# GpSimd gather loops of the two graph convolutions: a small scratch fill issued ahead of each indirect row gather

A Trainium2 kernel in raw Bass, reviewed for correctness before it was run.

## The reference

~~~python
import numpy as np
import jax
import jax.numpy as jnp
def _softmax(x, axis=-1):
    return jax.nn.softmax(x, axis=axis)
def _gelu(x):
    return jax.nn.gelu(x, approximate=True)
def _silu(x):
    return jax.nn.silu(x)
def _sigmoid(x):
    return jax.nn.sigmoid(x)
def _layernorm(x, axis=-1, eps=1e-05):
    m = jnp.mean(x, axis=axis, keepdims=True)
    v = jnp.var(x, axis=axis, keepdims=True)
    return (x - m) / jnp.sqrt(v + eps)
def _scatter_add(tgt, idx, src, axis=0):
    return tgt.at[idx].add(src)
def _segment_sum(src, seg, n):
    return jax.ops.segment_sum(src, seg, n)
kernel_name = 'mk_gnn_ffn_d2_gnn_r8_d787f3'
def setup_inputs(seed: int=0):
    np.random.seed(seed)
    _w = jnp.asarray
    def _rec_inputs():
        import jax
        import jax.numpy as jnp
        _gk = jax.random.key(seed)
        x = -0.0003713 + 1 * jax.random.normal(jax.random.fold_in(_gk, 1), (6250, 256), jnp.float32)
        _s = jax.random.randint(jax.random.fold_in(_gk, 2), (50000,), 0, 6250, jnp.int32)
        _d = jax.random.randint(jax.random.fold_in(_gk, 3), (50000,), 0, 6250, jnp.int32)
        _loop = jnp.arange(6250, dtype=jnp.int32)
        src = jnp.concatenate([_s, _d, _loop])
        dst = jnp.concatenate([_d, _s, _loop])
        _o = jnp.argsort(dst, stable=True)
        src = src[_o]
        dst = dst[_o]
        edge_weight = -7.32377e-05 + 0.176746 * jax.random.normal(jax.random.fold_in(_gk, 12), (106250,), jnp.float32)
        return (x, src, dst, edge_weight)
    x, src, dst, edge_weight = _rec_inputs()
    def _L0_gnn_setup():
        import jax, jax.numpy as jnp
        import numpy as np
        N_NODES = 6250
        NNZ = 200000
        D_FEAT = 256
        key = jax.random.key(seed)
        k_x, k_v, k_r, k_c = jax.random.split(key, 4)
        x = jax.random.normal(k_x, (N_NODES, D_FEAT), dtype=jnp.float32)
        std = 1.0 / np.sqrt(NNZ / N_NODES)
        values = jax.random.normal(k_v, (NNZ,), dtype=jnp.float32) * std
        row = jax.random.randint(k_r, (NNZ,), 0, N_NODES, dtype=jnp.int64)
        col = jax.random.randint(k_c, (NNZ,), 0, N_NODES, dtype=jnp.int64)
        return {'x': x, 'values': values, 'row': row, 'col': col}
    _L0_gnn_all = _L0_gnn_setup()
    _L0_gnn_in = {k: v for k, v in _L0_gnn_all.items() if k in ()}
    del _L0_gnn_all
    def _L0_ffn_setup():
        import jax, jax.numpy as jnp
        import numpy as np
        TOP_K = 2
        LN_EPS = 1e-05
        key = jax.random.key(seed)
        ks = jax.random.split(key, 8)
        B, S, D, E, H = (16, 1024, 256, 8, 1024)
        x = jax.random.normal(ks[0], (B, S, D), dtype=jnp.float32)
        Wr = jax.random.normal(ks[1], (D, E), dtype=jnp.float32) * 0.1
        br = jnp.zeros((E,), dtype=jnp.float32)
        ln_g = jnp.ones((E, D), dtype=jnp.float32)
        ln_b = jnp.zeros((E, D), dtype=jnp.float32)
        W1 = jax.random.normal(ks[2], (E, D, H), dtype=jnp.float32) * (1.0 / np.sqrt(D))
        b1 = jnp.zeros((E, H), dtype=jnp.float32)
        W2 = jax.random.normal(ks[3], (E, H, D), dtype=jnp.float32) * (1.0 / np.sqrt(H))
        b2 = jnp.zeros((E, D), dtype=jnp.float32)
        return {'x': x, 'Wr': Wr, 'br': br, 'ln_g': ln_g, 'ln_b': ln_b, 'W1': W1, 'b1': b1, 'W2': W2, 'b2': b2}
    _L0_ffn_all = _L0_ffn_setup()
    _L0_ffn_in = {k: v for k, v in _L0_ffn_all.items() if k in ('Wr', 'br', 'ln_g', 'ln_b', 'W1', 'b1', 'W2', 'b2')}
    del _L0_ffn_all
    def _L1_gnn_setup():
        import jax, jax.numpy as jnp
        import numpy as np
        N = 6250
        E = 200000
        D = 256
        H = 256
        EPS = 1e-05
        def _gcn_conv(x, src, dst, W, b):
            ones = jnp.ones((src.shape[0],), x.dtype)
            deg_out = jnp.maximum(jax.ops.segment_sum(ones, src, num_segments=N), 1.0)
            deg_in = jnp.maximum(jax.ops.segment_sum(ones, dst, num_segments=N), 1.0)
            h = x * (deg_out ** (-0.5))[:, None]
            h = h @ W
            m = jax.ops.segment_sum(h[src], dst, num_segments=N)
            return m * (deg_in ** (-0.5))[:, None] + b
        def _layer_norm(h, gamma, beta):
            mu = jnp.mean(h, axis=-1, keepdims=True)
            var = jnp.mean(jnp.square(h - mu), axis=-1, keepdims=True)
            return (h - mu) * jax.lax.rsqrt(var + EPS) * gamma + beta
        key = jax.random.key(seed)
        ks = jax.random.split(key, 9)
        x = jax.random.normal(ks[0], (N, D), jnp.float32)
        src = jax.random.randint(ks[1], (E,), 0, N)
        dst = jax.random.randint(ks[2], (E,), 0, N)
        W1 = jax.random.normal(ks[3], (D, H), jnp.float32) / np.sqrt(D).astype(np.float32)
        b1 = jnp.zeros((H,), jnp.float32)
        W2 = jax.random.normal(ks[4], (H, H), jnp.float32) / np.sqrt(H).astype(np.float32)
        b2 = jnp.zeros((H,), jnp.float32)
        gamma = jnp.ones((H,), jnp.float32)
        beta = jnp.zeros((H,), jnp.float32)
        return {'x': x, 'W1': W1, 'b1': b1, 'W2': W2, 'b2': b2, 'gamma': gamma, 'beta': beta, 'src': src, 'dst': dst}
    _L1_gnn_all = _L1_gnn_setup()
    _L1_gnn_in = {k: v for k, v in _L1_gnn_all.items() if k in ('W1', 'b1', 'W2', 'b2', 'gamma', 'beta')}
    del _L1_gnn_all
    def _L1_ffn_setup():
        import jax, jax.numpy as jnp
        import numpy as np
        B, S, D = (8, 512, 256)
        H = 4 * D
        CAPACITY = 0.5
        key = jax.random.key(seed)
        ks = jax.random.split(key, 6)
        x = jax.random.normal(ks[0], (B, S, D), dtype=jnp.float32)
        attention_mask = jnp.zeros((B, 1, 1, S), dtype=jnp.float32)
        wr = jax.random.normal(ks[1], (D, 1), dtype=jnp.float32) * 0.02
        br = jnp.zeros((1,), dtype=jnp.float32)
        w1 = jax.random.normal(ks[2], (D, H), dtype=jnp.float32) * 0.02
        b1 = jnp.zeros((H,), dtype=jnp.float32)
        w2 = jax.random.normal(ks[3], (H, D), dtype=jnp.float32) * 0.02
        b2 = jnp.zeros((D,), dtype=jnp.float32)
        return {'x': x, 'attention_mask': attention_mask, 'wr': wr, 'br': br, 'w1': w1, 'b1': b1, 'w2': w2, 'b2': b2}
    _L1_ffn_all = _L1_ffn_setup()
    _L1_ffn_in = {k: v for k, v in _L1_ffn_all.items() if k in ('attention_mask', 'wr', 'br', 'w1', 'b1', 'w2', 'b2')}
    del _L1_ffn_all
    return {'x': x, 'src': src, 'dst': dst, 'edge_weight': edge_weight, 'L0_ffn_Wr': _L0_ffn_in['Wr'], 'L0_ffn_br': _L0_ffn_in['br'], 'L0_ffn_ln_g': _L0_ffn_in['ln_g'], 'L0_ffn_ln_b': _L0_ffn_in['ln_b'], 'L0_ffn_W1': _L0_ffn_in['W1'], 'L0_ffn_b1': _L0_ffn_in['b1'], 'L0_ffn_W2': _L0_ffn_in['W2'], 'L0_ffn_b2': _L0_ffn_in['b2'], 'L1_gnn_W1': _L1_gnn_in['W1'], 'L1_gnn_b1': _L1_gnn_in['b1'], 'L1_gnn_W2': _L1_gnn_in['W2'], 'L1_gnn_b2': _L1_gnn_in['b2'], 'L1_gnn_gamma': _L1_gnn_in['gamma'], 'L1_gnn_beta': _L1_gnn_in['beta'], 'L1_ffn_attention_mask': _L1_ffn_in['attention_mask'], 'L1_ffn_wr': _L1_ffn_in['wr'], 'L1_ffn_br': _L1_ffn_in['br'], 'L1_ffn_w1': _L1_ffn_in['w1'], 'L1_ffn_b1': _L1_ffn_in['b1'], 'L1_ffn_w2': _L1_ffn_in['w2'], 'L1_ffn_b2': _L1_ffn_in['b2']}
def reference(x, src, dst, edge_weight, L0_ffn_Wr, L0_ffn_br, L0_ffn_ln_g, L0_ffn_ln_b, L0_ffn_W1, L0_ffn_b1, L0_ffn_W2, L0_ffn_b2, L1_gnn_W1, L1_gnn_b1, L1_gnn_W2, L1_gnn_b2, L1_gnn_gamma, L1_gnn_beta, L1_ffn_attention_mask, L1_ffn_wr, L1_ffn_br, L1_ffn_w1, L1_ffn_b1, L1_ffn_w2, L1_ffn_b2):
    import jax
    import jax.numpy as jnp
    def _L0_gnn_ref(x, values, row, col):
        import jax, jax.numpy as jnp
        import numpy as np
        N_NODES = 6250
        NNZ = 200000
        D_FEAT = 256
        msgs = values[:, None] * x[col]
        out = jax.ops.segment_sum(msgs, row, num_segments=N_NODES)
        return out
    def _L0_ffn_ref(x, Wr, br, ln_g, ln_b, W1, b1, W2, b2):
        import jax, jax.numpy as jnp
        import numpy as np
        TOP_K = 2
        LN_EPS = 1e-05
        B, S, D = x.shape
        N = B * S
        xt = x.reshape(N, D)
        logits = xt @ Wr + br
        probs = jax.nn.softmax(logits, axis=-1)
        top_p, top_idx = jax.lax.top_k(probs, TOP_K)
        weights = top_p / top_p.sum(axis=-1, keepdims=True)
        mu = xt.mean(axis=-1, keepdims=True)
        var = ((xt - mu) ** 2).mean(axis=-1, keepdims=True)
        xn = (xt - mu) * jax.lax.rsqrt(var + LN_EPS)
        xe = xn[None, :, :] * ln_g[:, None, :] + ln_b[:, None, :]
        h = jax.nn.gelu(jnp.einsum('end,edh->enh', xe, W1) + b1[:, None, :], approximate=False)
        y = jnp.einsum('enh,ehd->end', h, W2) + b2[:, None, :]
        y_tok = jnp.transpose(y, (1, 0, 2))
        sel = jnp.take_along_axis(y_tok, top_idx[:, :, None], axis=1)
        out = (weights[:, :, None] * sel).sum(axis=1)
        return out.reshape(B, S, D)
    def _L1_gnn_ref(x, W1, b1, W2, b2, gamma, beta, src, dst):
        import jax, jax.numpy as jnp
        import numpy as np
        N = 6250
        E = 200000
        D = 256
        H = 256
        EPS = 1e-05
        def _gcn_conv(x, src, dst, W, b):
            ones = jnp.ones((src.shape[0],), x.dtype)
            deg_out = jnp.maximum(jax.ops.segment_sum(ones, src, num_segments=N), 1.0)
            deg_in = jnp.maximum(jax.ops.segment_sum(ones, dst, num_segments=N), 1.0)
            h = x * (deg_out ** (-0.5))[:, None]
            h = h @ W
            m = jax.ops.segment_sum(h[src], dst, num_segments=N)
            return m * (deg_in ** (-0.5))[:, None] + b
        def _layer_norm(h, gamma, beta):
            mu = jnp.mean(h, axis=-1, keepdims=True)
            var = jnp.mean(jnp.square(h - mu), axis=-1, keepdims=True)
            return (h - mu) * jax.lax.rsqrt(var + EPS) * gamma + beta
        h = _gcn_conv(x, src, dst, W1, b1)
        h = jax.nn.relu(h)
        h = _gcn_conv(h, src, dst, W2, b2)
        h = _layer_norm(h, gamma, beta)
        return h
    def _L1_ffn_ref(x, attention_mask, wr, br, w1, b1, w2, b2):
        import jax, jax.numpy as jnp
        import numpy as np
        B, S, D = (8, 512, 256)
        H = 4 * D
        CAPACITY = 0.5
        b, s, d = x.shape
        weights = (jnp.einsum('bsd,do->bso', x, wr) + br)[..., 0]
        k = max(1, int(CAPACITY * s))
        kk = k - 1 if k > 1 else 1
        _, idx = jax.lax.top_k(weights, k)
        sel_idx = idx[:, :kk]
        sel = jnp.take_along_axis(x, sel_idx[:, :, None], axis=1)
        h = jax.nn.gelu(jnp.einsum('bkd,dh->bkh', sel, w1) + b1)
        y = jnp.einsum('bkh,hd->bkd', h, w2) + b2
        w_sel = jnp.take_along_axis(weights, sel_idx, axis=1)
        y = y * w_sel[..., None]
        batch_idx = jnp.arange(b)[:, None]
        processed = jnp.zeros_like(x).at[batch_idx, sel_idx].set(y)
        return processed + x
    x = x + _L0_gnn_ref(_layernorm(x, axis=-1), edge_weight, src, dst)
    x = x + _L0_ffn_ref(_layernorm(x, axis=-1)[None], L0_ffn_Wr, L0_ffn_br, L0_ffn_ln_g, L0_ffn_ln_b, L0_ffn_W1, L0_ffn_b1, L0_ffn_W2, L0_ffn_b2)[0]
    x = x + _L1_gnn_ref(_layernorm(x, axis=-1), L1_gnn_W1, L1_gnn_b1, L1_gnn_W2, L1_gnn_b2, L1_gnn_gamma, L1_gnn_beta, src, dst)
    x = x + _L1_ffn_ref(_layernorm(x, axis=-1)[None], L1_ffn_attention_mask, L1_ffn_wr, L1_ffn_br, L1_ffn_w1, L1_ffn_b1, L1_ffn_w2, L1_ffn_b2)[0]
    return x
_drawn_inputs = setup_inputs
def setup_inputs(seed=0):
    import zlib
    import numpy as np
    out = dict(_drawn_inputs(seed))
    spreads = {'L0_ffn_br': (0.0, 0.1),
     'L0_ffn_ln_g': (1.0, 0.2),
     'L0_ffn_ln_b': (0.0, 0.1),
     'L0_ffn_b1': (0.0, 0.1),
     'L0_ffn_b2': (0.0, 0.1),
     'L1_gnn_b1': (0.0, 0.1),
     'L1_gnn_b2': (0.0, 0.1),
     'L1_gnn_gamma': (1.0, 0.2),
     'L1_gnn_beta': (0.0, 0.1),
     'L1_ffn_b1': (0.0, 0.8),
     'L1_ffn_b2': (0.0, 0.8)}
    factors = {'L1_ffn_wr': 4.29, 'L1_ffn_w1': 8.0, 'L1_ffn_w2': 8.0}
    for name, (base, spread) in spreads.items():
        noise = np.random.default_rng([zlib.crc32(name.encode()), seed]).standard_normal(out[name].shape)
        drawn = base * np.exp(spread * noise) if base else spread * noise
        out[name] = jnp.asarray(drawn.astype(out[name].dtype))
    for name, factor in factors.items():
        out[name] = (out[name] * factor).astype(out[name].dtype)
    return out
~~~

## The kernel before

This version passed the check below.

Parts that the change does not touch are left out, as marked.

~~~python
import itertools
from contextlib import ExitStack
import concourse.bass as bass
from concourse import mybir
P = 128
ALU = mybir.AluOpType
ACT = mybir.ActivationFunctionType
F32 = mybir.dt.float32
BF16 = mybir.dt.bfloat16
I32 = mybir.dt.int32
I16 = mybir.dt.int16
AX = mybir.AxisListType
FAR = 1.0e6
EPS = 1.0e-5
IN_RANGE = "computed on the chip from counts, within its range for any input"
class Chain:
    def __init__(self, engine, sem):
        self.engine, self.sem, self.n, self.loop, self.k = engine, sem, 0, None, 0
    def __call__(self, instruction):
        instruction.then_inc(self.sem, 1)
        if self.loop is None:
            self.n += 1
# ... lines 23 to 34 left out
def gnn_program(nc, x, src, dst, edge_weight, Wr, br, ln_g, ln_b, W1, b1, W2, b2,
                gW1, gb1, gW2, gb2, gamma, beta, fwr, fbr, fw1, fb1, fw2, fb2, out):
    N, D = x.shape
    E = src.shape[0]
    NE, H = W1.shape[0], W1.shape[2]
    T = -(-N // P)
    LAST = N - (T - 1) * P
    KC = D // P
    HC = H // P
    NBLK = -(-E // P)
    TAIL = E - (NBLK - 1) * P
    U = 16
    UM = UC = 24
    U2 = 20
    NI = -(-(NBLK + T - 1) // U) * U
    ROUNDS = NI // U
    assert U == 16
    NIT = -(-NI // P)
    NIP = NIT * P
# ... lines 54 to 56 left out
    W = D + 2
    EC = 7 * P
    EP = -(-E // EC)
    FULL, PART = E // EC, E % EC
    assert 96 < FULL < EP < P and PART > 0
    CUTS = [40, 80]
    ENDS_AT = [c * EC for c in CUTS] + [E]
    COUNT = [EC * c for c in CUTS] + [EC * EP]
    NBS = [CUTS[0] * 7, (CUTS[1] - CUTS[0]) * 7, NBLK - CUTS[1] * 7]
    BASES = [0, (NBS[0] + 1) * P, (NBS[0] + NBS[1] + 2) * P]
    LENGTHS = [ENDS_AT[0], ENDS_AT[1] - ENDS_AT[0], E - ENDS_AT[1]]
    MSGS = BASES[2] + (NBS[2] + 1) * P
    FIRST = [NBS[0], NBS[0] + NBS[1]]
    MIX = [(f // 8, -(-(f + T - 1) // 8)) for f in FIRST]
    assert all(f % 8 == 0 and 8 * (b - a) <= 56 for f, (a, b) in zip(FIRST, MIX)) and MIX[0][1] < MIX[1][0]
    QUADS = [-(-(n + 2 * T - 1) // 4) for n in NBS]
    NQ = sum(QUADS)
    NPR = 2 * NQ
    GROUPS = [-(-2 * q // P) for q in QUADS]
    CH = 7
    NCH = T // CH
    assert CH * NCH == T
    PP = 2 * P
    NT = 2 * ((2 * N - NE) // PP + NE)
    KSEL = max(1, N // 2) - 1
    PAIRS_ = -(-T // 2)
    FPAD = T * P + 2 * P
    with ExitStack() as ctx:
        def sb(name, shape, dt=F32):
            return ctx.enter_context(nc.sbuf_tensor(name, shape, dt))
        def sem(name):
            return ctx.enter_context(nc.semaphore(name))
        def dram(name, shape, dt=F32):
            return nc.dram_tensor(name, shape, dt).ap()
# ... lines 91 to 98 left out
        WORK = 6700
        SMALL = 2496
# ... lines 101 to 105 left out
        IOTA = sb("iota", [P, P])
        IDENT = sb("ident", [P, P])
        ONES = sb("ones", [P, P])
        TRI = sb("tri", [P, P])
        TRIB = sb("trib", [P, 3, P], BF16)
        PT = sb("param_t", [P, P])
        WRS = sb("wrs", [P, KC, NE])
        B2B = sb("b2_rows", [P, NE * D])
        BRB = sb("brb", [P, NE + 1])
# ... lines 115 to 118 left out
        XACC = XACCf.rearrange("p (t d) -> p t d", d=D + 1)
        X = XACC[:, :, 0:D]
        W1B = [reg_a[:, k * KC * H:(k + 1) * KC * H].rearrange("p (c h) -> p c h", c=KC) for k in range(2)]
        XNf = reg_b[:, 0:T * D]
        XN = XNf.rearrange("p (t d) -> p t d", d=D)
        ACCf = reg_b[:, 0:T * (D + 1)]
        ACC = ACCf.rearrange("p (t d) -> p t d", d=D + 1)
# ... lines 126 to 129 left out
        DG = ta[:, 0:NIP].rearrange("p (k n) -> p k n", n=P)
        RF = ta[:, NIP:NIP + NIT * 2 * P].rearrange("p (k a j) -> p k a j", k=NIT, a=2)
        CD = work[:, 0:NIP]
        DREL = tables[:, 0:NIP]
        WT = tables[:, NIP:2 * NIP]
        SRCI = tables[:, 2 * NIP:3 * NIP].bitcast(I32)
        SB = tables[:, 3 * NIP:4 * NIP]
        OUT_OF = tables[:, 4 * NIP:5 * NIP]
        WRW = tables[:, 4 * NIP:4 * NIP + KC * P].rearrange("p (c n) -> p c n", c=KC)
        CSP = tables[:, 5 * NIP:5 * NIP + NPR]
        RELQ = tables[:, 5 * NIP + NPR:5 * NIP + NPR + 32]
# ... lines 141 to 148 left out
        ROW_D, ROW_SA, ROW_SB = rows[0:1, 0:NIP], rows[0:1, NIP:NIP + NPR], rows[0:1, NIP + NPR:NIP + 2 * NPR]
        ROW_C, ROW_N, ROW_L = (rows[0:1, a_:a_ + n_] for a_, n_ in
                               ((NIP + 2 * NPR, NI), (NIP + 2 * NPR + NI, NI // 4), (NIP + 2 * NPR + NI + NI // 4, NB4)))
        at = NIP + 2 * NPR + NI + NI // 4 + NB4
        ROW_R, ROW_P = rows[0:1, NIP:2 * NIP], rows[0:1, at:at + T]
# ... lines 154 to 161 left out
        DSTR, SRCR, DSTF, HIB, CMPD, CMPS, PADM, PADR, MASKS, PICK, FIXS = carve(0, EC + 2, EC, EC + 2, EC, EC // 2, EC // 2, W,
                                                                           3 * P, 3 * (EC // 2), 52, 104)
        DSTR, SRCR, PADR = DSTR.bitcast(I32), SRCR.bitcast(I32), PADR.bitcast(I32)
        HID, HIS = (a_.bitcast(BF16) for a_ in (HIB[:, 0:EC // 2], HIB[:, EC // 2:EC]))
        CMPD, CMPS = CMPD.bitcast(BF16), CMPS.bitcast(BF16)
        MASKS = [CMPD] + [MASKS[:, k * (EC // 2):(k + 1) * (EC // 2)].bitcast(BF16) for k in range(3)]
        PICK = PICK.bitcast(BF16)
        CMPS2 = DSTR.bitcast(BF16)[:, 0:EC]
        OHR = 20
        OHP = ta[:, 0:OHR * P].rearrange("p (s n) -> p s n", n=P)
        DIST = ta[:, OHR * P:(OHR + 8) * P].rearrange("p (s n) -> p s n", n=P)
        assert T * (D + 1) + (OHR + 8) * P <= NE * KC * H and OHR % 4 == 0 and NI % 4 == 0
        G, BOH8 = carve(0, UM * W, 2 * 246)
        G = G.rearrange("p (u w) -> p u w", w=W)
        GCf = work[:, 0:UC * (D + 1)]
        GC = GCf.rearrange("p (u w) -> p u w", w=D + 1)
# ... lines 178 to 182 left out
        BOHP = [BOH8[:, k * 246:(k + 1) * 246].bitcast(BF16)[:, 0:10 * T].rearrange("p (j t) -> p j t", t=T) for k in range(2)]
        BOH8 = [b_[:, 1:10, :] for b_ in BOHP]
        OHT = ta[:, 0:8 * P].rearrange("p (s n) -> p s n", n=P)
        ROWB = ta[:, 8 * P:16 * P].bitcast(BF16).rearrange("p (k n) -> p k n", k=2)
        RANKS = ta[:, 16 * P:16 * P + 8 * T].rearrange("p (j t) -> p j t", t=T)
        RD = ta[:, 24 * P:24 * P + NIT * P // 2].bitcast(BF16).rearrange("p (k j) -> p k j", j=P)
        MIXT = tables[:, 5 * NIP + NPR + 32:5 * NIP + NPR + 32 + 8 * T].rearrange("p (j t) -> p j t", t=T)
        at = 5 * NIP + NPR + 32 + 8 * T
        PAIRS = tables[:, at:at + 246].bitcast(BF16)[:, 0:10 * T].rearrange("p (j t) -> p j t", t=T)
        FOURS = [tables[:, at + 246 + k * 196:at + 246 + (k + 1) * 196].bitcast(BF16).rearrange("p (j t) -> p j t", t=T)
# ... lines 193 to 195 left out
        QW = 4 * W
        CMPB = reg_b[:, T * D + 3 * P:T * D + 3 * P + NIT * NB4].rearrange("p (k g) -> p k g", g=NB4)
        ENDS = reg_b[:, T * D + 3 * P + NIT * NB4:T * D + 3 * P + (NIT + 1) * NB4]
        at = T * D + 3 * P + (NIT + 1) * NB4
        BLKF, BLKT = reg_b[0:1, at:at + NIP], reg_b[0:1, at + NIP:at + 2 * NIP].bitcast(I32)
        assert at + 2 * NIP <= NE * HC * D
        SOHS = ta[:, 16 * P + 8 * T:24 * P + 8 * T].rearrange("p (k s n) -> p k s n", k=2, n=P)
        SOHA = work[:, 0:8 * P].rearrange("p (k s n) -> p k s n", k=2, n=P)
        DISTA = work[:, 8 * P:16 * P].rearrange("p (k s n) -> p k s n", k=2, n=P)
        SROW = ta[:, 8 * P:8 * P + NIT * P].bitcast(I32).rearrange("p (k j) -> p k j", j=P)
        SROWF = ta[:, 0:NIT * P].rearrange("p (k j) -> p k j", j=P)
        BSRC = tables[:, 3 * NIP:4 * NIP].bitcast(I32)
        DGQ = reg_b[:, T * D:T * D + 3 * P].rearrange("p (k n) -> p k n", n=P)
        QG = [reg_b[:, T * D + k * QW:T * D + (k + 1) * QW] for k in range(3)] + [B2B[:, 0:QW]]
        QG += [work[:, 16 * P + k * QW:16 * P + (k + 1) * QW] for k in range(4)]
        assert 16 * P + 4 * QW <= WORK
        QG = [q_.rearrange("p (b w) -> p b w", w=W) for q_ in QG]
        assert T * D + 3 * QW <= NE * HC * D and QW <= NE * D
        XR, XT, ZB = carve(0, 2 * CH * D, 2 * D, 2 * D)
        XR = XR.rearrange("p (s t d) -> p s t d", s=2, d=D)
        XT = XT.rearrange("p (s c n) -> p s c n", s=2, c=KC)
        ZB = ZB.rearrange("p (s d) -> p s d", s=2)
        TE = T * NE
        LG, PR, EQ, OHB, TOT, INC, TI = carve(0, TE, TE, TE, 2 * TE, 2 * TE, 2 * TE, 4 * T)
        A_OH = work[:, 0:8 * P]
        at = 9 * TE + 4 * T
        B_OH, C_OH = work[:, at:at + 16 * NT], work[:, at + 16 * NT:at + 24 * NT]
        assert 8 * P <= 3 * TE and at + 24 * NT <= WORK
        C_OH = C_OH.rearrange("p (s n) -> p s n", s=8)
        A_OH = A_OH.rearrange("p (s n) -> p s n", s=8)
        B_OH = B_OH.rearrange("p (s n) -> p s n", s=8)
        IDT = INC[:, TE:TE + T]
        GT = INC[:, TE + T:TE + 3 * T].rearrange("p (s t) -> p s t", s=2)
        PR3, EQ3, LG3 = (a_.rearrange("p (t e) -> p t e", e=NE) for a_ in (PR, EQ, LG))
        OH1, OH2 = (OHB[:, k * TE:(k + 1) * TE].rearrange("p (t e) -> p t e", e=NE) for k in range(2))
        EXC, PA = TOT[:, 0:TE], TOT[:, TE:2 * TE].rearrange("p (t e) -> p t e", e=NE)
        HILO = TI[:, 0:4 * T].rearrange("p (h s t) -> p h s t", h=2, s=2)
        TII = EQ[:, 0:4 * T].bitcast(I32).rearrange("p (h s t) -> p h s t", h=2, s=2)
        HTB, GX, XE, YO, HS = carve(0, HC * PP, 2 * D, KC * PP, 4 * D, D)
        HT = [h_.rearrange("p (c n) -> p c n", c=HC) for h_ in (HTB, tables[:, 4096:4096 + HC * PP])]
        GX = GX.rearrange("p (h d) -> p h d", h=2)
        XE = XE.rearrange("p (c n) -> p c n", c=KC)
        YO = YO.rearrange("p (b h d) -> p b h d", b=2, h=2)
# ... lines 239 to 244 left out
        FBR = BRB[:, NE:NE + 1]
# ... lines 246 to 251 left out
        BOH = sm(26).bitcast(BF16)
        PIDX = sm(32).bitcast(I32)
        POS, JUNK = sm(8), sm(64)
        CNT = sm(104)
        START1, START2, BASE, DELTA1 = (sm(T + 1) for _ in range(4))
        TAIL_AT = 24 * P + NIT * P // 2
        START3, DELTA2 = (ta[:, TAIL_AT + k * (T + 1):TAIL_AT + (k + 1) * (T + 1)] for k in range(2))
        at = TAIL_AT + 2 * (T + 1)
        SEL = [ta[:, at + 56 * k:at + 56 * k + 8 * (MIX[k][1] - MIX[k][0])] for k in range(2)]
        STARTS, DELTA = [START1, START2, START3], [DELTA1, DELTA2]
        assert 24 * P + 8 * T <= TAIL_AT and at + 112 <= NE * KC * H - T * (D + 1)
        J14 = sm(NIT)
        ZERO = sm(2 * NT)
        MV = sm(4 * T).rearrange("p (s t k) -> p s t k", s=2, k=2)
        MV6 = sm(2 * 6 * CH).rearrange("p (s t k) -> p s t k", s=2, k=6)
        SQ, RS, NB = (sm(2 * T).rearrange("p (s t) -> p s t", s=2) for _ in range(3))
# ... lines 268 to 270 left out
        SGN = sm(T - 1)
        J7 = sm(NIT)
        ST, STI, BLF, ENF, NB49, INCL, OFF, KK, DK, TJ = (sm(T + 1) for _ in range(10))
        BSEL, KSL, ATB, ATK, ATC = (sm(NIT) for _ in range(5))
        BLKI = sm(NIT).bitcast(I32)
        STI = STI.bitcast(I32)
        VAL = sm(T)
        WV = sm(T)
        HITS = EQ[:, 0:7 * T].rearrange("p (k t) -> p k t", t=T)
        RM, PK = sm(T), sm(2 * T).rearrange("p (s t) -> p s t", s=2)
        DESC, TOFF, TLN, PB = (sm(NE) for _ in range(4))
        TILER, LESS, PERM = START2[:, 0:T], ENF[:, 0:T], sm(T)
        NBT, BLS, KEY, BLKS = DO, DI, T1, KSL.bitcast(I32)
        COL3, TILEC, ATT = sm(4), sm(1), sm(NIT)
        TLI = sm(NE).bitcast(I32)
        SC = sm(24)
        CNTS = sm(7)
        BITS, SOME = CNT[:, 0:77].bitcast(I32).rearrange("p (r k) -> p r k", k=7), START1[:, 0:T]
        MINUS_G, MINUS_F = sm(1), sm(1)
        EDGE = sm(3).bitcast(I32)
        EF, EI = sm(5), sm(3).bitcast(I32)
        DISORDER = sm(1).bitcast(I32)
        assert taken[0] <= SMALL, taken[0]
        ps = [ctx.enter_context(nc.psum_tensor(f"bank{k}", [P, 512], F32)) for k in range(8)]
        sems = {}
        def z(name):
            if name not in sems:
                sems[name] = ctx.enter_context(nc.semaphore(name))
# ... lines 299 to 307 left out
        POOL_ = mybir.EngineType.Pool
        PE_, DVE_, SP_, ACT_ = (mybir.EngineType.PE, mybir.EngineType.DVE, mybir.EngineType.SP,
                                mybir.EngineType.Activation)
        block = ctx.enter_context(nc.Block())
        NORMS = dict(ln0=("a", 0), ln1=("a", 1), ln3=("a", 2))
# ... lines 313 to 323 left out
        B_ACT = 5
        LN_A, LN_B = 3, 5
        CONST = 8
        ROW_AT = (2, 3, 4, 5, 10, 11, 12, 17, 18, 19, 24, 25, 26, 28)
        SUM_AT = [b + 4 for a, b in MIX]
        RATE = [6, 6]
        def quads_by(n):
            return sum(min(QUADS[k], max(0, n + 1 - SUM_AT[k]) * RATE[k] // 2) for k in range(2))
        EARLY = quads_by(NB8 - 1)
# ... lines 333 to 363 left out
        PAR_IN = 7 * 16
        MOE_STEPS = NT // 2
        SEARCH = [(28, 3), (25, 3), (22, 3), (19, 3), (16, 3), (13, 3), (10, 3), (7, 3), (4, 3), (1, 3), (0, 1)]
        MOE = dict(tag="moe", tiles=NT, tiles_before=0, bias=4 * NE, gelu=ACT.Gelu, table=xn2_t, target=x2_t)
        assert (T - 1) * NE + P <= 512 and KC * P <= NIP
        TILES_BEFORE = dict(rt=0, c1=T, c2=2 * T)
        AHEAD = 3
# ... lines 371 to 375 left out
        READY = [NI if 2 * j + 2 > T - 1 else (2 * j + 2) * (NBLK + T - 1) // (T - 1) for j in range(PAIRS_)]
        assert T % 2 == 1 and NBLK + T - 1 <= NI
        LAST_J = PAIRS_ - 1
        DIT = GW1.rearrange("p c d -> p (c d)")[0:T, 0:P]
# ... lines 380 to 383 left out
        TAIL_J = next(j for j in range(PAIRS_) if READY[j] + AT_FTR > NI + 1)
        END = READY[LAST_J] + AT_NORM4 + 11
# ... lines 386 to 485 left out
                                 ).then_inc(z(f"rows_out{(c - 3) % 2}"), 16)
            sp.dma_start(x2_t[T * P:FPAD, :].rearrange("(k p) d -> p k d", p=P), X[:, 0:2, :]).then_inc(z("x1_out"), 16)
            sp.wait_ge(z("x1_out"), 16 * (NCH + 1))
            sp.wait_ge(*norms("ln1", "norm", NCH))
            sp.wait_ge(z("tile_mm"), T)
            for k in range(2):
                sp.wait_ge(*rows_out(k, 0))
            for e in range(NE):
                sp.dma_start(w2s[:, e, :, :], W2[e].rearrange("(c p) d -> p c d", p=P)).then_inc(z("w2_in"), 16)
            sp.wait_ge(z("experts_set"), 1)
            for j in range(NT // 2):
                e = expert(SP_, j)
                if j >= 2:
                    sp.wait_ge(z("net_mm1"), (j - 1) * HC)
                sp.dma_start(W1B[j % 2], W1[bass.ds(e, 1), :, :].rearrange("o (c p) h -> p (o c) h", p=P)
                             ).then_inc(z(f"w1_in{j % 2}"), 16)
            for k in range(2):
                sp.wait_ge(z(f"net_added{k}"), 16 * (NT // 2))
            for c in range(NCH):
                sp.dma_start(X[:, c * CH:(c + 1) * CH, :], nodes(x2_t, c)).then_inc(z(f"x_in{c}"), 16)
            for to, a in ((GW1, gW1), (GW2X[:, :, 0:D], gW2)):
                sp.dma_start(to, a.rearrange("(c p) d -> p c d", p=P)).then_inc(z("tail_in"), 16)
            for to, a in ((GB1B, gb1), (GB2X[:, 0:D], gb2), (GAMB, gamma), (BETB, beta), (FB2B, fb2)):
                sp.dma_start(to, row1(a, D)).then_inc(z("tail_in"), 16)
            sp.dma_start(FWRB, row1(fwr.rearrange("d o -> (d o)"), D)).then_inc(z("tail_in"), 16)
            for c in range(NCH):
                sp.wait_ge(*norms("ln3", "norm", c + 1))
                sp.dma_start(nodes(conv1_t, c), XR[:, c % 2, :, :]).then_inc(z(f"rows_out{c % 2}"), 16)
            def arrived(tag, k):
                sp.wait_ge(z(f"conv_in{k % (UC // 4)}"), gathered(tag, k))
                sp.sem_inc(z(f"{tag}_landed"), min(4, NBLK - 4 * k))
            def reloads():
                for r in range(T):
                    v = table_offsets(SP_, ROW_P[:, r:r + 1], T - 1)
                    sp.dma_start(X[:, r, :], x2_t[bass.ds(v[0] * P, P), :]).then_inc(z(f"x_in{r // CH}"), 16)
                    yield
            def relays(tag, side):
                for k in range(AHEAD):
                    arrived(tag, k)
                for k in range(NB4 - AHEAD):
                    if k < NB4 - UC // 4:
                        sp.wait_ge(z(f"{tag}_mm"), sp.value_load(ROW_L[:, k:k + 1], min_val=1, max_val=NI))
                        sp.sem_inc(z(f"{tag}_free"), 4)
                    arrived(tag, k + AHEAD)
                    if k % 4 == 3:
                        next(side, None)
            sp.dma_start(fw1s[:, :, :], fw1.rearrange("(c p) h -> p c h", p=P)).then_inc(z("fw_in"), 16)
            relays("p1", reloads())
            sp.wait_ge(z("conv_add"), NI)
            sp.dma_start(fw2a, fw2[0:HC5 * P, :].rearrange("(c p) d -> p c d", p=P)).then_inc(z("fw_in"), 16)
            sp.dma_start(fw2b, fw2[HC5 * P:H, :].rearrange("(c p) d -> p c d", p=P)).then_inc(z("fw_in"), 16)
            for c in range(NCH):
                sp.wait_ge(z("relu1"), (c + 1) * CH)
                sp.dma_start(nodes(conv2_t, c), XR[:, c % 2, :, :]).then_inc(z(f"rows_out{c % 2}"), 16)
            for r in range(0, T - 1, 2):
                v = table_offsets(SP_, ROW_P[:, r:r + 1], T - 2)
                sp.wait_ge(z("sum_set"), r + 1)
                sp.dma_start(out[bass.ds(v[0] * P, P), :], X[:, r, :]).then_inc(z("sum_out"), 16)
            sp.wait_ge(z("sum_set"), T)
            sp.dma_start(out[(T - 1) * P:N, :], X[0:LAST, T - 1, :]).then_inc(z("sum_out"), 16)
            sp.wait_ge(z("sum_out"), 16 * T)
            sp.wait_ge(z("par_in"), PAR_IN)
            sp.wait_ge(z("b2_in"), 16)
            for k in range(2):
                sp.wait_ge(z(f"net_added{k}"), 16 * (NT // 2))
        @block.gpsimd
        def _(pool):
            g = nc.gpsimd
            ok = dict(allow_small_or_imprecise_dtypes=True)
            g.iota(IOTA[:], [[1, P]], base=0, channel_multiplier=0, **ok).then_inc(z("const"), 1)
            g.iota(J7, [[P, NIT]], base=0, channel_multiplier=1, **ok).then_inc(z("const"), 1)
            g.iota(J14, [[2 * P, NIT]], base=0, channel_multiplier=2, **ok).then_inc(z("const"), 1)
            g.iota(PCOL, [[0, 1]], base=0, channel_multiplier=1, **ok).then_inc(z("const"), 1)
            g.memset(ONES[:], 1.0).then_inc(z("const"), 1)
            g.memset(IDENT[:], 0.0).then_inc(z("const"), 1)
            pool.wait_ge(z("const"), 6)
            g.affine_select(out=IDENT[:], in_=IDENT[:], compare_op=ALU.not_equal, fill=1.0, base=0,
                            pattern=[[1, P]], channel_multiplier=-1).then_inc(z("const"), 1)
            g.affine_select(out=TRI[:], in_=ONES[:], compare_op=ALU.is_gt, fill=0.0, base=0,
                            pattern=[[1, P]], channel_multiplier=-1).then_inc(z("const"), 1)
            pool.wait_ge(z("rec_in"), 9 * 16)
            pool.wait_ge(z("disorder_set"), 1)
            with pool.If(disorder(POOL_) > 0):
                pool.dma_start(raw.rearrange("b a j -> b (a j)"), rec.rearrange("b a j -> b (a j)")
                               ).then_inc(z("fix_in"), 16)
                pool.wait_ge(z("fix_in"), 16)
                with pool.Fori(0, NBLK) as b_:
                    pool.dma_start(EDGE[:, :], raw[bass.ds(b_, 1), :, :].rearrange("b a j -> j (b a)"),
                                   allow_slow_non_contiguous=True).then_inc(z("fix_in"), 16)
                    pool.wait_ge(z("fix_idx"), b_ + 1)
                    pool.sem_inc(z("turn"), 1)
                    for a_ in range(3):
                        pool.wait_ge(z("const"), CONST)
                        g.indirect_dma_start(rec.rearrange("b a (j o) -> (b a j) o", o=1),
                                             bass.IndirectOffsetOnAxis(ap=EI[:, 1:2], axis=0),
                                             EDGE[:, a_:a_ + 1], None, element_offset=a_ * P,
                                             bounds_check=(NBLK - 1) * 3 * P + P - 1, oob_is_err=False
                                             ).then_inc(z("fix_in"), 16)
                    pool.wait_ge(z("fix_in"), b_ * 64 + 80)
            pool.wait_ge(z("blocks_set"), 1)
            for k in range(NIT):
                g.indirect_dma_start(recs[:, k, :, :].rearrange("p a j -> p (a j)"), None,
                                     rec.rearrange("b a j -> b (a j)"),
                                     bass.IndirectOffsetOnAxis(ap=BLKI[:, k:k + 1], axis=0)
                                     ).then_inc(z("rec_out"), 16)
            pool.wait_ge(z("msg_pad"), 64)
            for i in range(NI):
                u = i % UM
                if i % 8 == 0:
                    pool.wait_ge(z("m_idx"), i // 8 + 1)
                    pool.wait_ge(z("m_src"), i // 8 + 1)
                pool.wait_ge(z("m_row"), i + 1)
                g.indirect_dma_start(msgs, bass.IndirectOffsetOnAxis(ap=PIDX[:, i % 32:i % 32 + 1], axis=0),
                                     G[:, u, :], None, bounds_check=BASES[2] + LENGTHS[2] - 1, oob_is_err=False
                                     ).then_inc(z(f"ring_dma{u // 4}"), 16)
            def network(tag, tiles, tiles_before, table, target, **_):
                pairs, before = tiles // 2, tiles_before // 2
                def gather(j):
                    if j:
                        pool.wait_ge(z("net_tr"), j + before)
                    for h in range(2):
                        g.indirect_dma_start(GX[:, h, :], None, table,
                                             bass.IndirectOffsetOnAxis(ap=gidx_t[:, 2 * j + h:2 * j + h + 1], axis=0)
                                             ).then_inc(z(f"net_in{h}"), 16)
                def scatter(j):
                    for h in range(2):
                        pool.wait_ge(z("net_out"), 2 * (j + before) + h + 1)
                        if j and h == 0:
                            for k in range(2):
                                pool.wait_ge(z(f"net_added{k}"), 16 * (j + before))
                        g.indirect_dma_start(target, bass.IndirectOffsetOnAxis(
                            ap=sidx_t[:, 2 * j + h:2 * j + h + 1], axis=0),
                            YO[:, j % 2, h, :], None, compute_op=ALU.add).then_inc(z(f"net_added{h}"), 16)
                pool.wait_ge(z("slots"), 1)
                for j in range(min(3, pairs)):
                    gather(j)
                for j in range(pairs):
                    if j + 3 < pairs:
                        gather(j + 3)
                    scatter(j)
            def gathers(tag, table):
                for b_ in range(NBLK):
                    u = b_ % UC
                    if b_ >= UC and b_ % 4 == 0:
                        pool.wait_ge(z(f"{tag}_free"), b_ - UC + 4)
                    g.indirect_dma_start(GC[:, u, 0:D], None, table,
                                         bass.IndirectOffsetOnAxis(ap=BSRC[:, b_:b_ + 1], axis=0)
                                         ).then_inc(z(f"conv_in{u // 4}"), 16)
            def gathers_by_rank(table):
                for i in range(NI):
                    u = i % U2
                    if i >= U2 and i % 4 == 0:
                        pool.wait_ge(z("p2_mm"), i - U2 + 4)
                    g.indirect_dma_start(GC2[:, u, :], None, table,
                                         bass.IndirectOffsetOnAxis(ap=source_rank(i), axis=0)
                                         ).then_inc(z(f"conv_in{u // 4}"), 16)
            pool.wait_ge(z("table_set"), 4)
            for k in range(NIT):
                for a_, index in enumerate((BLKI, BLKS)):
                    g.indirect_dma_start(RC2I[:, k, a_, :], None, rec.rearrange("b a j -> (b a) j"),
                                         bass.IndirectOffsetOnAxis(ap=index[:, k:k + 1], axis=0)
                                         ).then_inc(z("rec_out"), 16)
            pool.wait_ge(z("s_add"), NPR)
            pool.wait_ge(z("x1_out"), 16 * (NCH + 1))
            for k in range(2):
                pool.wait_ge(*rows_out(k, 0))
            network(**MOE)
            for k in range(2):
                pool.wait_ge(z(f"net_added{k}"), 16 * (NT // 2))
            pool.wait_ge(z("net_mm2"), NT)
            g.memset(ACCf, 0.0).then_inc(z("acc_zero"), 1)
            for k in range(2):
                pool.wait_ge(*rows_out(k, 1))
            pool.wait_ge(z("bsrc_set"), 1)
            gathers("p1", conv1_t)
            for k in range(2):
                pool.wait_ge(*rows_out(k, 2))
            pool.wait_ge(z("conv_add"), NI)
            gathers_by_rank(conv2_t)
        @block.scalar
        def _(act):
            a = nc.scalar
            astep = Chain(act, z("a_step"))
            def ln_std(tag, c, s=0, twice=False):
                act.wait_ge(*norms(tag, "var", c + 1))
                a.activation(SQ[:, s, c * CH:(c + 1) * CH], MV[:, s, c * CH:(c + 1) * CH, 1], ACT.Sqrt,
                             bias=EPSC2 if twice else EPSC, scale=1.0 + EPS if twice else 1.0
                             ).then_inc(norms(tag, "std")[0], 1)
            def ln_apply(tag, c, src, dst_, s=0, between=None):
                act.wait_ge(*norms(tag, "scale", c + 1))
                for i in range(CH):
                    t = c * CH + i
                    ins = a.activation(dst_(i), src(i), ACT.Identity, bias=NB[:, s, t:t + 1], scale=RS[:, s, t:t + 1])
                    if between is not None:
                        between(t)
                ins.then_inc(norms(tag, "norm")[0], 1)
            act.wait_ge(z("edges_f"), 1)
            act.wait_ge(z("small_set"), 1)
            for b in range(B_ACT, T):
                astep(a.activation(CMPS[0:EP, :], HIS[0:EP, :], ACT.Sign, bias=SGN[0:EP, b - 1:b], scale=-1.0,
                                   accum_out=CNT[0:EP, 52 + b:53 + b]))
            for chunks, stds in ((range(0, LN_A), range(0, LN_B)), (range(LN_A, NCH), range(LN_B, NCH))):
                for c in stds:
                    ln_std("ln0", c)
                for c in chunks:
                    ln_apply("ln0", c, lambda i: X[:, c * CH + i, :], lambda i: XN[:, c * CH + i, :])
            act.wait_ge(z("rec_used"), NIT)
            act.wait_ge(z("rec_in"), 9 * 16)
            act.wait_ge(z("msg_pad"), 64)
            for i in range(NI):
                u = i % UM
                act.wait_ge(z("m_mm"), i + 1)
                if i >= UM and i % 4 == 0:
                    act.wait_ge(z(f"ring_dma{u // 4}"), 64 * (i // UM))
                a.activation(G[:, u, 0:D], ps[i % 3][:, 0:D], ACT.Copy, scale=WT[:, i:i + 1]).then_inc(z("m_row"), 1)
            landed(act, NI)
            for q in range(EARLY, NQ):
                if by_act(q):
                    k, user = q // 2 % 2, hots_user(q)
                    act.wait_ge(z("s_rel"), q + 1)
                    for b_ in range(4):
                        ins = a.activation(DISTA[:, k, b_, :], IOTA[:], ACT.Abs, bias=relative(q)[:, b_:b_ + 1],
                                           scale=-1.0)
                    ins.then_inc(z("s_dist"), 1)
                    act.wait_ge(z("s_dist"), hots_made(q)[1])
                    if user is not None:
                        act.wait_ge(z("s_mm"), 4 * (user + 1))
                    a.activation(SOHA[:, k, :, :], DISTA[:, k, :, :], ACT.Relu, scale=-1.0, bias=ONES[:, 0:1]
                                 ).then_inc(z("s_oh_act"), 1)
            def inv_root(tag, y):
                act.wait_ge(z(f"{tag}_y"), 1)
                a.activation(SQ[:, 0, :], y, ACT.Sqrt).then_inc(z(f"{tag}_root"), 1)
            def scale_onehots(tag, tiles, steps):
                for n in range(steps):
                    t = n % T
                    act.wait_ge(z("inv_oh"), n + 1)
                    a.activation(B_OH[:, n % 8, 0:tiles], C_OH[:, n % 8, 0:tiles], ACT.Copy, scale=IDT[:, t:t + 1]
                                 ).then_inc(z("inv_scaled"), 1)
            def network(tag, tiles, tiles_before, bias, gelu, **_):
                pairs, before = tiles // 2, tiles_before // 2
                act.wait_ge(z("slots"), 1)
                for j in range(pairs):
                    e = expert(ACT_, j) if tag == "moe" else None
                    if j >= 2:
                        act.wait_ge(z("net_mm2"), 2 * (j - 1 + before))
                    for k in range(HC):
                        col = bias + k if e is None else e * HC + (bias + k)
                        act.wait_ge(z("net_mm1"), (j + before) * HC + k // 2 * 2 + 2)
                        a.activation(HT[j % 2][:, k, :], ps[1 + k // 2][:, k % 2 * PP:(k % 2 + 1) * PP], gelu,
                                     bias=PT[:, bass.ds(col, 1)]).then_inc(z("net_gelu"), 1)
            def evacuate(tag, t):
                act.wait_ge(z("tile_tr"), t + 1 + TILES_BEFORE[tag])
                if t >= 2:
                    act.wait_ge(z("tile_mm"), t - 1 + TILES_BEFORE[tag])
                a.copy(XT[:, t % 2, :, :].rearrange("p c n -> p (c n)"), ps[t % 2][:, 0:D]).then_inc(z("tile_xt"), 1)
            inv_root("do", DI)
            for c in range(NCH + 1):
                if c < NCH:
                    ln_std("ln1", c, 0, True)
                if c >= 1:
                    ln_apply("ln1", c - 1, lambda i: X[:, (c - 1) * CH + i, :], lambda i: ACC[:, (c - 1) * CH + i, 0:D], 0,
                             (lambda t: evacuate("rt", t - CH)) if c > 1 else None)
            act.wait_ge(z("ln1_y"), 1)
            a.activation(SQ[:, 1, :], MV[:, 0, :, 1], ACT.Sqrt, bias=EPSC).then_inc(z("ln1_root"), 1)
            for t in range(T - CH, T):
                evacuate("rt", t)
            act.wait_ge(z("logits_set"), 1)
            a.activation(PR, LG, ACT.Exp).then_inc(z("exp_set"), 1)
            scale_onehots("moe", NT, 2 * T)
            network(**MOE)
            for c in range(NCH + 1):
                if c < NCH:
                    ln_std("ln3", c)
                if c >= 1:
                    if c >= 3:
                        act.wait_ge(*rows_out((c - 1) % 2, 1, (c - 1) // 2))
                    ln_apply("ln3", c - 1, lambda i: X[:, (c - 1) * CH + i, :], lambda i: XR[:, (c - 1) % 2, i, :])
            def target_hots(tag):
                def distances(i):
                    if i >= 8:
                        act.wait_ge(z("conv_oh"), i - 4)
                    for k in range(i, i + 4):
                        ins = a.activation(DIST[:, k % 8, :], IOTA[:], ACT.Abs, bias=DREL[:, k:k + 1], scale=-1.0)
                    ins.then_inc(z("conv_dist"), 4)
                act.wait_ge(z("conv_ready"), 1)
                distances(0)
                for i in range(0, NI, 4):
                    if i + 4 < NI:
                        distances(i + 4)
                    act.wait_ge(z("conv_dist"), i + 4)
                    if i >= OHR:
                        act.wait_ge(z(f"{tag}_mm"), i - OHR + 4)
                    a.activation(OHP[:, i % OHR:i % OHR + 4, :], DIST[:, i % 8:i % 8 + 4, :], ACT.Relu, scale=-1.0,
                                 bias=ONES[:, 0:1]).then_inc(z("conv_oh"), 4)
            target_hots("p1")
            inv_root("di", RM)
            evacuate("c1", 0)
            for t in range(T):
                if t + 1 < T:
# ... lines 785 to 875 left out
        def _(v):
# ... lines 877 to 974 left out
            def offsets(nblk, j_of, groups):
# ... lines 976 to 980 left out
                for k in range(groups):
                    v.tensor_scalar(JUNK[:, 0:T - 1], OFF[:, 1:T], j_of[:, k:k + 1], None, ALU.is_le, ALU.add,
                                    accum_out=BSEL[:, k:k + 1])
                    step(v.scalar_tensor_tensor(TJ[:, 0:T - 1], OFF[:, 1:T], j_of[:, k:k + 1], DK[:, 0:T - 1],
# ... lines 985 to 1017 left out
            with v.If(disorder(DVE_) > 0):
                fix = Chain(v, z("fix_step"))
                with v.Fori(0, NBLK) as b_:
# ... lines 1021 to 1027 left out
                    v.wait_ge(z("fix_rank"), b_ * 2 + 2)
                    fix(v.scalar_tensor_tensor(JUNK[:, 0:T], ps[5][:, 0:T], 1.0, BOH[:, 0:T], ALU.mult, ALU.mult,
                                                accum_out=EF[:, 1:2]))
                    fix(v.tensor_scalar(EF[:, 0:1], EF[:, 0:1], 0.0, FAR, ALU.is_lt, ALU.mult))
# ... lines 1032 to 1101 left out
            HI = DG.rearrange("p k n -> p (k n)").bitcast(I32)
# ... lines 1103 to 1156 left out
            def pair_tables():
# ... lines 1158 to 1205 left out
                def own(row, to):
                    step(v.scalar_tensor_tensor(JUNK[:, 0:T], row, 1.0, IDENT[:, 0:T], ALU.mult, ALU.mult, accum_out=to))
                yield False
                step(v.scalar_tensor_tensor(KEY, NBT, 64.0, IOTA[:, 0:T], ALU.mult, ALU.add))
# ... lines 1210 to 1212 left out
                own(BLS, COL3[:, 2:3])
                step(v.tensor_scalar(JUNK[:, 0:T], KEY, COL3[:, 0:1], None, ALU.is_lt, ALU.add, accum_out=COL3[:, 3:4]))
                step(v.tensor_scalar(PERM, IOTA[:, 0:T], COL3[:, 3:4], None, ALU.is_equal))
                flat = DGQ.rearrange("p k n -> p (k n)")
# ... lines 1217 to 1631 left out
            ROUND = [0]
# ... lines 1633 to 1639 left out
            THR, SIGN, KTH, NEED = (SC[:, k:k + 1] for k in range(2, 6))
            CAND, KEEP = SC[:, 6:13], SC[:, 13:20]
# ... lines 1642 to 2038 left out
_INS = ['x', 'src', 'dst', 'edge_weight', 'L0_ffn_Wr', 'L0_ffn_br', 'L0_ffn_ln_g', 'L0_ffn_ln_b', 'L0_ffn_W1',
        'L0_ffn_b1', 'L0_ffn_W2', 'L0_ffn_b2', 'L1_gnn_W1', 'L1_gnn_b1', 'L1_gnn_W2', 'L1_gnn_b2', 'L1_gnn_gamma',
        'L1_gnn_beta', 'L1_ffn_wr', 'L1_ffn_br', 'L1_ffn_w1', 'L1_ffn_b1', 'L1_ffn_w2', 'L1_ffn_b2']
def kernel(**inputs):
# ... lines 2043 to 2048 left out
    for name in _INS:
        a = _np.ascontiguousarray(inputs[name])
        arrays[f"in_{name}_dram"] = a
        args.append(nc.dram_tensor(f"in_{name}_dram", a.shape, _mybir.dt.from_np(a.dtype), kind="ExternalInput").ap())
    shape = inputs["x"].shape
    args.append(nc.dram_tensor("out_0_dram", shape, _mybir.dt.from_np(_np.dtype("float32")),
# ... lines 2055 to 2059 left out
~~~

## The change

Both gather loops on the GpSimd queue, `gathers` for the first convolution and `gathers_by_rank` for the second, now issue a small fill of the scratch tile `JUNK` before each indirect DMA. This changes how GpSimd work and descriptor generation are spaced along the queue. The gathered rows, their slots and every semaphore count stay as they were, and no result reads the value placed in `JUNK`.

~~~diff
--- before.py
+++ after.py
@@ -627,16 +627,18 @@
                 for b_ in range(NBLK):
                     u = b_ % UC
                     if b_ >= UC and b_ % 4 == 0:
                         pool.wait_ge(z(f"{tag}_free"), b_ - UC + 4)
+                    g.memset(JUNK, 0.0)
                     g.indirect_dma_start(GC[:, u, 0:D], None, table,
                                          bass.IndirectOffsetOnAxis(ap=BSRC[:, b_:b_ + 1], axis=0)
                                          ).then_inc(z(f"conv_in{u // 4}"), 16)
             def gathers_by_rank(table):
                 for i in range(NI):
                     u = i % U2
                     if i >= U2 and i % 4 == 0:
                         pool.wait_ge(z("p2_mm"), i - U2 + 4)
+                    g.memset(JUNK, 0.0)
                     g.indirect_dma_start(GC2[:, u, :], None, table,
                                          bass.IndirectOffsetOnAxis(ap=source_rank(i), axis=0)
                                          ).then_inc(z(f"conv_in{u // 4}"), 16)
             pool.wait_ge(z("table_set"), 4)
~~~

## The check

The check is the build for the chip, then a run in the instruction-level simulator with its race detector on. The run must end, and the outputs must be finite and agree with the reference within bounds. The ways it can end:

A. it passes
B. a data race: two accesses to the same memory (SBUF, PSUM or DRAM) that nothing orders, a PSUM bank conflict among them
C. a semaphore race: a wait that different increments can meet, or an increment or clear that is not ordered with a wait and can change what the wait sees
D. deadlock or hang: instructions wait on each other for ever, whether the build finds the cycle, the simulator stops, or the run times out
E. NaN or inf turns up in an output or on the way
F. wrong values: finite, but they differ from the reference by more than the check allows
G. a read of memory that was never written or still holds another tile's data, or an access out of bounds
H. the build refuses the kernel: no space, an operand or instruction that the hardware rules do not allow, or a check of the builder such as low-precision accumulation
I. the chip stops the program with an error

## The review, before the run

**What is added.** `g.memset(JUNK, 0.0)` runs once per gather. With E = 106250, NBLK is 831. With T = 49, NI is 880. That makes 831 + 880 = 1711 fills of the same 128 x 64 fp32 bytes. None carries a `then_inc`, and none is preceded by a wait for the one before it.

**Semaphore counts, safe.** The fill increments nothing, so `conv_in{u // 4}` still gets 16 per gather. The waits `b_ - UC + 4` on `p1_free` and `i - U2 + 4` on `p2_mm` are unchanged. The relays on SP count DMA completions and `p1_mm`. No new wait exists, so no cycle can form.

**Gather slots, safe.** `GC[:, u, 0:D]` (24 slots) and `GC2[:, u, :]` (20 slots) keep their reuse waits. `JUNK` comes from its own `sm(64)` cut and is not part of `work` or `tables`. The fill therefore cannot touch `GC`, `BSRC` or a rank index.

**Legality and values, safe.** GpSimd may write SBUF, the tile is fp32 and aligned, and zero is finite. In the visible code `JUNK` is only the discarded elementwise output of instructions whose real result goes to `accum_out`. Zeros there cannot change an output.

**Against earlier Vector work, probably safe.** `JUNK` belongs to VectorE: `offsets`, the disorder repair and `own` all write it. These look like table construction. Their scratch (`DGQ`, `CMPB`, `ENDS`) lies in `reg_b`, which the expert weights appear to reuse. GpSimd reaches `gathers` only after the whole expert network and `pool.wait_ge(z("bsrc_set"), 1)`. Those writes should be ordered before the first fill.

**Against later Vector work, open.** If the top-k search or tie handling writes `JUNK` again, the only path from a fill to that write is the `conv_in` increment of the DMA issued after it. That increment reports the gather's bytes, not completion of the memset. No shown line publishes the end of any fill, and the omitted VectorE code cannot close this.

**Fill against fill, the least trusted place.** On trips 0 to 23 of `gathers` the branch `b_ >= UC` is false. The queue then holds memset, DMA, memset, DMA and so on, with no wait at all. Trip 1's memset writes the bytes trip 0's memset wrote, and nothing states that the first has finished.

From trip 24 on there is a wait every fourth trip, on a semaphore that descends from DMA completions. Three of every four fills still have no wait before them. `gathers_by_rank` repeats this: trips 0 to 19 never wait.

On silicon, each Q7 core writes its own 16 partitions in its own order, and all the values are zero. The bytes cannot come out wrong from this pair. A race detector that orders accesses by semaphores sees two overlapping writes with no edge between them.

The rest of the kernel is written as if same-engine order needs an edge:
- GpSimd waits on its own `const` count before rewriting `IDENT`.
- ScalarE waits on its own `s_dist` and `conv_dist`.
- The repeated throwaway writes to `CMPS` go through `astep`, and those to `JUNK` through `step`. The shown part of `Chain` holds the engine, the semaphore and a count, which suggests a wait after every instruction. For `CMPS`, with distinct `accum_out` columns, the repeated output is the visible conflict.

The new fills are a shared throwaway output without that discipline. The intervening indirect DMA is not a documented completion barrier for a compute instruction. The Trainium skill's "GPSIMD Engine Reference" says consecutive Pool instructions do not synchronise the cores and that completion gates whatever waits on the instruction's semaphore.

**What would make it pass.** The detector would have to accept program order for two writes on one engine, and `JUNK` would have to go unused by VectorE during and after the convolutions. The first is plausible, because the writes are in order per partition. The second cannot be excluded from the visible code.

Chances: A 0.33, B 0.61, C 0.01, D 0.01, E 0.01, F 0.01, G 0.01, H 0.01, I 0.00.

Forecast: B.

## The result

The version failed with a data race.

~~~text
RaceCondition: Single-core race (core 0)
WRITE(small) without proper synchronization with prior op WRITE(small) which is Pool instruction #1140, but this WRITE is only synchronized with Pool instructions through #13.
Prior Instruction I-14786 :  PL Memset wait:S[bsrc_set]>=1 out=[dt.float32@small_set+66:[[2496, 128], [1, 64]]] mode=Const constant=0 
Current Instruction I-14790 :  PL Memset out=[dt.float32@small_set+66:[[2496, 128], [1, 64]]] mode=Const constant=0 
~~~

## The repair

A later version passed the same check. Against the failing version:

~~~diff
--- before.py
+++ after.py
@@ -622,28 +622,31 @@
                 for j in range(pairs):
                     if j + 3 < pairs:
                         gather(j + 3)
                     scatter(j)
             def gathers(tag, table):
                 for b_ in range(NBLK):
                     u = b_ % UC
                     if b_ >= UC and b_ % 4 == 0:
                         pool.wait_ge(z(f"{tag}_free"), b_ - UC + 4)
-                    g.memset(JUNK, 0.0)
+                    if b_:
+                        pool.wait_ge(z("paced"), b_)
+                    g.memset(JUNK[:, 0:16], 0.0).then_inc(z("paced"), 1)
                     g.indirect_dma_start(GC[:, u, 0:D], None, table,
                                          bass.IndirectOffsetOnAxis(ap=BSRC[:, b_:b_ + 1], axis=0)
                                          ).then_inc(z(f"conv_in{u // 4}"), 16)
             def gathers_by_rank(table):
                 for i in range(NI):
                     u = i % U2
                     if i >= U2 and i % 4 == 0:
                         pool.wait_ge(z("p2_mm"), i - U2 + 4)
-                    g.memset(JUNK, 0.0)
+                    pool.wait_ge(z("paced"), NBLK + i)
+                    g.memset(JUNK[:, 0:16], 0.0).then_inc(z("paced"), 1)
                     g.indirect_dma_start(GC2[:, u, :], None, table,
                                          bass.IndirectOffsetOnAxis(ap=source_rank(i), axis=0)
                                          ).then_inc(z(f"conv_in{u // 4}"), 16)
             pool.wait_ge(z("table_set"), 4)
             for k in range(NIT):
                 for a_, index in enumerate((BLKI, BLKS)):
                     g.indirect_dma_start(RC2I[:, k, a_, :], None, rec.rearrange("b a j -> (b a) j"),
                                          bass.IndirectOffsetOnAxis(ap=index[:, k:k + 1], axis=0)
                                          ).then_inc(z("rec_out"), 16)
~~~

## Which parts matter

Each of these was run through the same check:

- only the part of the repair at lines 631 to 631 (from `g.memset(JUNK, 0.0)`) of the failing version: failed with a data race, as before
- only the part of the repair at lines 640 to 640 (from `g.memset(JUNK, 0.0)`) of the failing version: failed with a data race, as before

## Why

**The lines.** The fault is `g.memset(JUNK, 0.0)`, added in both gather loops. Every trip writes the same bytes of `JUNK`. No fill carries a `then_inc`, so no wait in these loops stands for the end of one.

**How the message comes about.** The tool names two Pool memsets on one address, `small_set+66:[[2496, 128], [1, 64]]`. The row pitch is `SMALL = 2496`, and the 64 columns fit `sm(64)`. The offset 66 fits the cuts in front of `JUNK` if `BOH` is the first: 26 + 32 + 8.

The prior memset waits on `S[bsrc_set]>=1`. That wait, `pool.wait_ge(z("bsrc_set"), 1)`, stands directly before `gathers("p1", conv1_t)`, so the prior memset is the fill of trip 0. The current memset shows no wait.

That fits a fill of the opening trips. With `UC` = 24, `b_ >= UC and b_ % 4 == 0` is false on trips 0 to 23, and the queue runs fill, gather, fill, gather. The gather's `then_inc` reports its own DMA, not the fill before it.

So when the second write comes, its known order on Pool stops at an old point: the write is "only synchronized with Pool instructions through #13", while the first fill is #1140. For these two fills the detector does not take program order on Pool for completion.

**The repair.** Each fill now ends in `.then_inc(z("paced"), 1)`, and the next fill waits for it. In the first loop, trip b waits for `paced` to reach b, and exactly b fills have incremented it. The `if b_:` only skips the empty wait of trip 0.

NBLK is 831, so the second loop waits for `NBLK + i`, which is 831 plus the i fills already made there. Its first wait also orders the second loop's first fill after the first loop's last. Over 831 + 880 = 1711 fills, each write starts only after the one before it has completed. That orders the writes for real; it does not merely hide them.

**What the part runs decide.** Repairing line 631 alone still raced: the second loop keeps 880 unordered fills. Repairing line 640 alone also raced: the first loop is unchanged. Both parts are needed.

The second part could not have stood alone in any case. Its first wait asks for 831 and the first loop would have given no increments. The race was reported before that could matter.

The narrowing to `JUNK[:, 0:16]` does not order anything, since all the fills still share those 16 columns. It was not run on its own. Dropping the fills returns the earlier passing version.

**Not settled.** The part runs do not show which pair each one reported. The repaired version passed with fills of columns 0 to 15. It says nothing about columns 16 to 63 against VectorE, although the shown VectorE writes of `JUNK` begin at column 0. What Pool instruction #13 is has not been counted from the printed lines.

## On a chip

This pair should do no harm on a chip: both writes put zero into the same bytes, and no shown line uses the value in `JUNK`. By the Trainium skill's "GPSIMD Engine Reference", each core serves its own 16 partitions and takes its share of the next instruction only after finishing the last, so the two fills should land in order per partition. Nothing shown was run on a chip.

## The review in hindsight

The review was right, and named the kind of pair the tool reported: one fill against an earlier one in `gathers`. The deciding step was to ask what publishes the end of a fill: "Trip 1's memset writes the bytes trip 0's memset wrote, and nothing states that the first has finished." It also saw that the gather's increment speaks only for the gather's bytes.

The supporting evidence held one flaw. The review says the repeated throwaway writes to `JUNK` go through `step`. In `offsets`, `v.tensor_scalar(JUNK[:, 0:T - 1], ...` is issued bare, and only the instruction after it on the same engine goes through `step`. That line looks like a counter-example and deserved a sentence. There a counted VectorE instruction follows in each trip; in the Pool loops only a DMA follows, and its count belongs to the DMA.

The stronger precedent was also quoted: GpSimd itself waits on `const` before rewriting `IDENT`. Given that, 0.33 for a pass leaned more on program order than the code supported. The open suspicion about later VectorE writes was not what the tool reported.

## What to carry to other kernels

A scratch output that nobody reads is still a write. When a loop repeats it on GpSimd, ScalarE or VectorE, check that each write waits for the completion of the last, or that the writes go to different bytes. A DMA issued after a compute instruction, with no wait or explicit drain between them, reports its own bytes, so its semaphore does not stand for that instruction. When one fault is pasted into two loops, repair both, and where they share a semaphore, carry the count of the first loop into the waits of the second.
